# A change to a kernel

A Trainium2 kernel in Tile for eight cores. Each change is traced through the code before it is run; then its result is given, and at the end why.

## The reference

~~~python
import numpy as np
import jax
import jax.numpy as jnp
def _softmax(x, axis=-1):
    return jax.nn.softmax(x, axis=axis)
def _gelu(x):
    return jax.nn.gelu(x, approximate=True)
def _silu(x):
    return jax.nn.silu(x)
def _sigmoid(x):
    return jax.nn.sigmoid(x)
def _layernorm(x, axis=-1, eps=1e-05):
    m = jnp.mean(x, axis=axis, keepdims=True)
    v = jnp.var(x, axis=axis, keepdims=True)
    return (x - m) / jnp.sqrt(v + eps)
def _scatter_add(tgt, idx, src, axis=0):
    return tgt.at[idx].add(src)
def _segment_sum(src, seg, n):
    return jax.ops.segment_sum(src, seg, n)
kernel_name = 'mk_seq_preln_d1_jaxref_r4_a3904e'
def setup_float32(seed: int=0):
    np.random.seed(seed)
    _w = jnp.asarray
    def _L0_attn_setup():
        import jax, jax.numpy as jnp
        from jax import lax
        import numpy as np
        B, S, D = (4, 512, 256)
        D_INNER, D_STATE, D_CONV = (512, 16, 4)
        def silu(v):
            return v * jax.nn.sigmoid(v)
        key = jax.random.key(0)
        ks = jax.random.split(key, 7)
        return {'x': jax.random.normal(ks[0], (B, S, D), jnp.float32), 'w_in': jax.random.normal(ks[1], (D, 2 * D_INNER), jnp.float32) * 0.02, 'conv_w': jax.random.normal(ks[2], (D_INNER, 1, D_CONV), jnp.float32) * 0.1, 'conv_b': jax.random.normal(ks[3], (D_INNER,), jnp.float32) * 0.01, 'w_B': jax.random.normal(ks[4], (D_INNER, D_STATE), jnp.float32) * 0.02, 'w_C': jax.random.normal(ks[5], (D_STATE, D_INNER), jnp.float32) * 0.02, 'w_out': jax.random.normal(ks[6], (D_INNER, D), jnp.float32) * 0.02}
    _L0_attn_in = _L0_attn_setup()
    def _L0_ffn_setup():
        import jax, jax.numpy as jnp
        import numpy as np
        TOP_K = 2
        key = jax.random.key(0)
        ks = jax.random.split(key, 6)
        B, S, D, E = (8, 1024, 256, 8)
        s = 1.0 / np.sqrt(D)
        return {'x': jax.random.normal(ks[0], (B, S, D), dtype=jnp.float32), 'Wr': jax.random.normal(ks[1], (D, E), dtype=jnp.float32) * s, 'br': jnp.zeros((E,), dtype=jnp.float32), 'W1': jax.random.normal(ks[2], (E, D, D), dtype=jnp.float32) * s, 'b1': jnp.zeros((E, D), dtype=jnp.float32), 'W2': jax.random.normal(ks[3], (E, D, D), dtype=jnp.float32) * s, 'b2': jnp.zeros((E, D), dtype=jnp.float32)}
    _L0_ffn_in = _L0_ffn_setup()
    _d = {'L0_attn_x': _L0_attn_in['x'], 'L0_attn_w_in': _L0_attn_in['w_in'], 'L0_attn_conv_w': _L0_attn_in['conv_w'], 'L0_attn_conv_b': _L0_attn_in['conv_b'], 'L0_attn_w_B': _L0_attn_in['w_B'], 'L0_attn_w_C': _L0_attn_in['w_C'], 'L0_attn_w_out': _L0_attn_in['w_out'], 'L0_ffn_Wr': _L0_ffn_in['Wr'], 'L0_ffn_br': _L0_ffn_in['br'], 'L0_ffn_W1': _L0_ffn_in['W1'], 'L0_ffn_b1': _L0_ffn_in['b1'], 'L0_ffn_W2': _L0_ffn_in['W2'], 'L0_ffn_b2': _L0_ffn_in['b2']}
    _x0 = _d['L0_attn_x']
    _d['L0_attn_x'] = jax.random.normal(jax.random.fold_in(jax.random.key(0), 1), (8, 1024, 256), dtype=_x0.dtype)
    del _x0
    return _d
def reference_float32(L0_attn_x, L0_attn_w_in, L0_attn_conv_w, L0_attn_conv_b, L0_attn_w_B, L0_attn_w_C, L0_attn_w_out, L0_ffn_Wr, L0_ffn_br, L0_ffn_W1, L0_ffn_b1, L0_ffn_W2, L0_ffn_b2):
    def _L0_attn_ref(x, w_in, conv_w, conv_b, w_B, w_C, w_out):
        import jax, jax.numpy as jnp
        from jax import lax
        import numpy as np
        B, S, D = (4, 512, 256)
        D_INNER, D_STATE, D_CONV = (512, 16, 4)
        def silu(v):
            return v * jax.nn.sigmoid(v)
        d_inner = conv_w.shape[0]
        d_conv = conv_w.shape[2]
        xz = x @ w_in
        xp, z = jnp.split(xz, 2, axis=-1)
        xc = lax.conv_general_dilated(xp.transpose(0, 2, 1), conv_w, window_strides=(1,), padding=[(d_conv - 1, 0)], dimension_numbers=('NCH', 'OIH', 'NCH'), feature_group_count=d_inner)
        xc = (xc + conv_b[None, :, None]).transpose(0, 2, 1)
        xc = silu(xc)
        h0 = jnp.zeros((xc.shape[0], w_B.shape[1]), xc.dtype)
        def step(h, xt):
            h = h * 0.9 + 0.1 * (xt @ w_B)
            return (h, h @ w_C)
        _, ys = lax.scan(step, h0, xc.transpose(1, 0, 2))
        y = ys.transpose(1, 0, 2) * silu(z)
        return y @ w_out
    def _L0_ffn_ref(x, Wr, br, W1, b1, W2, b2):
        import jax, jax.numpy as jnp
        import numpy as np
        TOP_K = 2
        k = TOP_K
        scores0 = x[:, 0, :] @ Wr + br
        _, idx = jax.lax.top_k(scores0, k)
        W1g, b1g = (W1[idx], b1[idx])
        W2g, b2g = (W2[idx], b2[idx])
        h = jnp.einsum('bsd,bkde->bkse', x, W1g) + b1g[:, :, None, :]
        h = jax.nn.gelu(h, approximate=False)
        o = jnp.einsum('bkse,bkef->bksf', h, W2g) + b2g[:, :, None, :]
        return jnp.sum(o, axis=1) / k
    x = L0_attn_x
    x = x + _L0_attn_ref(_layernorm(x, axis=-1), L0_attn_w_in, L0_attn_conv_w, L0_attn_conv_b, L0_attn_w_B, L0_attn_w_C, L0_attn_w_out)
    x = x + _L0_ffn_ref(_layernorm(x, axis=-1), L0_ffn_Wr, L0_ffn_br, L0_ffn_W1, L0_ffn_b1, L0_ffn_W2, L0_ffn_b2)
    return x
_drawn_inputs = setup_float32
def setup_float32(seed=0):
    import zlib
    import numpy as np
    out = dict(_drawn_inputs(seed))
    spreads = {'L0_ffn_br': (0.0, 0.1), 'L0_ffn_b1': (0.0, 0.8), 'L0_ffn_b2': (0.0, 2.0)}
    factors = {'L0_attn_w_in': 8.0,
     'L0_attn_conv_w': 8.0,
     'L0_attn_conv_b': 8.0,
     'L0_attn_w_B': 8.0,
     'L0_attn_w_C': 8.0,
     'L0_attn_w_out': 8.0,
     'L0_ffn_Wr': 3.65,
     'L0_ffn_W1': 3.131,
     'L0_ffn_W2': 2.772}
    for name, (base, spread) in spreads.items():
        noise = np.random.default_rng([zlib.crc32(name.encode()), seed]).standard_normal(out[name].shape)
        drawn = base * np.exp(spread * noise) if base else spread * noise
        out[name] = jnp.asarray(drawn.astype(out[name].dtype))
    for name, factor in factors.items():
        out[name] = (out[name] * factor).astype(out[name].dtype)
    return out
def setup_inputs():
    return {k: jnp.asarray(v).astype(jnp.bfloat16) for k, v in setup_float32(0).items()}
def reference(**inputs):
    out = reference_float32(**{k: v.astype(jnp.float32) for k, v in inputs.items()})
    return jax.tree.map(lambda v: v.astype(jnp.bfloat16), out)
~~~

## The kernel

This version passes the check below.

~~~python
import numpy as np
import concourse.bass as bass
from concourse import mybir
from concourse.libnrt import (
    PhysicalAddress,
    get_dma_mask_from_physical,
    logical_to_physical_core_id,
)
F32 = mybir.dt.float32
BF = mybir.dt.bfloat16
U32 = mybir.dt.uint32
ALU = mybir.AluOpType
ACT = mybir.ActivationFunctionType
ENG = mybir.EngineType
S, D, DI, NS, NE = 1024, 256, 512, 16, 8
EPS = 1e-5
def input_shard_spec():
    return {"L0_attn_x": (("core_a", "core_b", "hbm"), None, None)}
def kernel(tc, ins, outs):
    nc = tc.nc
    x, w_in = ins["L0_attn_x"], ins["L0_attn_w_in"]
    conv_w, conv_b = ins["L0_attn_conv_w"], ins["L0_attn_conv_b"]
    w_B, w_C, w_out = ins["L0_attn_w_B"], ins["L0_attn_w_C"], ins["L0_attn_w_out"]
    Wr, br = ins["L0_ffn_Wr"], ins["L0_ffn_br"]
    W1, b1, W2, b2 = (ins["L0_ffn_" + n] for n in ("W1", "b1", "W2", "b2"))
    out = outs[0]
    ident_d = nc.inline_tensor(
        np.concatenate([np.eye(128), np.tile(np.eye(32), (4, 1))], axis=1).astype(np.float32),
        name="ident_tbl",
    )
    with (
        tc.tile_pool(name="const", bufs=1) as cp,
        tc.tile_pool(name="work", bufs=1) as wp,
        tc.tile_pool(name="small", bufs=2) as sp,
        tc.tile_pool(name="ps", bufs=8, space=bass.MemoryType.PSUM) as pp,
    ):
        def psum(dt=F32, n=512):
            return pp.tile([128, n], dt, name="ps", tag="ps")
        xs = [cp.tile([128, 2, D], BF, name=f"x{g}") for g in range(4)]
        xv = x[0].rearrange("(g p j) d -> g p j d", g=4, p=128)
        wi = cp.tile([128, 2, 2 * DI], BF, name="wi")
        wiv = w_in.rearrange("(k p) n -> p k n", p=128)
        nc.sync.dma_start(out=xs[0][:], in_=xv[0])
        nc.scalar.dma_start(out=xs[1][:], in_=xv[1])
        nc.sync.dma_start(out=wi[:, :, 0:DI], in_=wiv[:, :, 0:DI])
        nc.scalar.dma_start(out=wi[:, :, DI:], in_=wiv[:, :, DI:])
        nc.sync.dma_start(out=xs[2][:], in_=xv[2])
        nc.sync.dma_start(out=xs[3][:], in_=xv[3])
        ident_f = cp.tile([128, 160], F32, name="ident_f")
        nc.gpsimd.dma_start(out=ident_f[:], in_=ident_d[:])
        cw = cp.tile([128, 4, 4], BF, name="cw")
        nc.gpsimd.dma_start(out=cw[:], in_=conv_w.rearrange("(m p) o k -> p m (o k)", p=128))
        cb = cp.tile([128, 4], BF, name="cb")
        wB = cp.tile([128, 4, 32], BF, name="wB")
        nc.vector.memset(wB[:], 0.0)
        for m in range(4):
            ps_ = slice(32 * m, 32 * m + 32)
            nc.gpsimd.dma_start(
                out=cb[ps_, :],
                in_=conv_b[128 * m : 128 * m + 128].rearrange("(g i) -> i g", g=4),
                allow_slow_non_contiguous=True,
            )
            nc.gpsimd.dma_start(
                out=wB[ps_, :, 0:NS],
                in_=w_B[128 * m : 128 * m + 128, :].rearrange("(g i) s -> i g s", g=4),
            )
        wC = cp.tile([128, DI], BF, name="wC")
        nc.vector.memset(wC[:], 0.0)
        for q in range(4):
            nc.sync.dma_start(out=wC[32 * q : 32 * q + NS, :], in_=w_C[:, :])
        wo = cp.tile([128, 4, D], BF, name="wo")
        nc.sync.dma_start(out=wo[:], in_=w_out.rearrange("(m p) d -> p m d", p=128))
        wr = cp.tile([128, 2, NE], BF, name="wr")
        nc.sync.dma_start(out=wr[:], in_=Wr.rearrange("(k p) e -> p k e", p=128))
        brs = cp.tile([1, NE], BF, name="brs")
        nc.sync.dma_start(out=brs[:], in_=br[None, :])
        ident = cp.tile([128, 128], BF, name="ident")
        nc.vector.tensor_copy(ident[:], ident_f[:, 0:128])
        m32 = cp.tile([128, 32], BF, name="m32")
        nc.vector.tensor_copy(m32[:], ident_f[:, 128:160])
        cwf = cp.tile([128, 4, 4], F32, name="cwf")
        nc.vector.tensor_copy(cwf[:], cw[:])
        cbf = cp.tile([128, 4], F32, name="cbf")
        nc.vector.tensor_copy(cbf[:], cb[:])
        dg = cp.tile([128, 16, 32], BF, name="dg")
        for i in range(16):
            nc.vector.tensor_scalar(
                out=dg[:, i, :], in0=m32[:], scalar1=cwf[:, i // 4, i % 4 : i % 4 + 1],
                scalar2=None, op0=ALU.mult,
            )
        nhalf = cp.tile([128, 2], F32, name="nhalf")
        nc.vector.memset(nhalf[:], -0.5)
        decay = cp.tile([128, 512], F32, name="decay")
        nc.vector.memset(decay[:], 0.9)
        xnT = wp.tile([128, 2, S], BF, name="xnT")
        x1nT = wp.tile([128, 2, S], BF, name="x1nT")
        xpT = wp.tile([128, 4, S + 3], BF, name="xpT")
        nc.vector.memset(xpT[:, :, 0:3], 0.0)
        h = [wp.tile([128, 512], BF, name=f"h{i}") for i in range(2)]
        x1 = [wp.tile([128, 2, D], BF, name=f"x1_{g}") for g in range(4)]
        x1b = [wp.tile([128, 2, D], BF, name=f"x1b_{g}") for g in range(4)]
        w1s = wp.tile([128, 2, 2, D], BF, name="w1s")
        w2s = wp.tile([128, 2, 2, D], BF, name="w2s")
        b1s = wp.tile([128, 2, 2], BF, name="b1s")
        b2s = wp.tile([128, 2, D], BF, name="b2s")
        b2h = wp.tile([128, D], F32, name="b2h")
        mine = [wp.tile([128, 2, D], BF, name=f"mine{g}") for g in range(4)]
        recv = [wp.tile([128, 8, 2 * D], BF, name=f"recv{g}") for g in range(4)]
        def layernorm_T(src, dst, g):
            st = sp.tile([128, 2, 6], F32, name="st")
            mv = sp.tile([128, 2, 2], F32, name="mv")
            for j in range(2):
                nc.vector.bn_stats(out=st[:, j, :], in_=src[:, j, :])
            for j in range(2):
                nc.vector.bn_aggr(out=mv[:, j, :], in_=st[:, j, :])
            ve = sp.tile([128, 2], F32, name="ve")
            nc.vector.tensor_scalar(out=ve[:], in0=mv[:, :, 1], scalar1=EPS, scalar2=None, op0=ALU.add)
            rs = sp.tile([128, 2], F32, name="rs")
            nc.gpsimd.tensor_tensor(out=rs[:], in0=ve[:], in1=nhalf[:], op=ALU.pow)
            xn = sp.tile([128, 2, D], BF, name="xn")
            for j in range(2):
                nc.vector.tensor_scalar(
                    out=xn[:, j, :], in0=src[:, j, :], scalar1=mv[:, j, 0:1],
                    scalar2=rs[:, j : j + 1], op0=ALU.subtract, op1=ALU.mult,
                )
            pt = psum(BF, 1024)
            ptv = pt[:, 0:512].rearrange("p (k j c) -> p k j c", k=2, j=2)
            for j in range(2):
                for k in range(2):
                    nc.tensor.transpose(ptv[:, k, j, :], xn[:, j, 128 * k : 128 * k + 128], ident[:])
            for k in range(2):
                nc.vector.tensor_copy(
                    dst[:, k, 256 * g : 256 * g + 256].rearrange("p (c j) -> p c j", j=2),
                    ptv[:, k].rearrange("p j c -> p c j"),
                )
        def stage1(hf):
            for g in (2 * hf, 2 * hf + 1):
                layernorm_T(xs[g], xnT, g)
            t0 = 512 * hf
            sz = sp.tile([128, 4, 512], BF, name="sz")
            for m in range(4):
                ps = psum()
                for k in range(2):
                    nc.tensor.matmul(ps[:], wi[:, k, 128 * m : 128 * m + 128],
                                     xnT[:, k, t0 : t0 + 512], start=k == 0, stop=k == 1)
                nc.vector.tensor_copy(xpT[:, m, 3 + t0 : 3 + t0 + 512], ps[:])
            for m in range(4):
                ps = psum()
                for k in range(2):
                    nc.tensor.matmul(ps[:], wi[:, k, DI + 128 * m : DI + 128 * m + 128],
                                     xnT[:, k, t0 : t0 + 512], start=k == 0, stop=k == 1)
                nc.scalar.activation(sz[:, m, :], ps[:], ACT.Silu)
            cps = [psum() for _ in range(4)]
            for kk in range(4):
                for g in range(4):
                    for m in range(4):
                        r = slice(32 * g, 32 * g + 32)
                        nc.tensor.matmul(
                            cps[g][32 * m : 32 * m + 32, :], dg[r, 4 * m + kk, :],
                            xpT[r, m, t0 + kk : t0 + kk + 512], start=kk == 0, stop=kk == 3,
                        )
            xc = sp.tile([128, 4, 512], BF, name="xc")
            for g in range(4):
                nc.scalar.activation(xc[:, g, :], cps[g][:], ACT.Silu, bias=cbf[:, g : g + 1])
            ups = psum()
            for g in range(4):
                nc.tensor.matmul(ups[32 * g : 32 * g + 32, :], wB[:, g, :], xc[:, g, :], start=True, stop=True)
            nc.vector.tensor_tensor_scan(
                out=h[hf][:], data0=decay[:], data1=ups[:],
                initial=0.0 if hf == 0 else h[0][:, 511:512], op0=ALU.mult, op1=ALU.add,
            )
            yT = sp.tile([128, 4, 512], BF, name="yT")
            for m in range(4):
                ps = psum()
                nc.tensor.matmul(ps[:], wC[:, 128 * m : 128 * m + 128], h[hf][:], start=True, stop=True)
                nc.vector.scalar_tensor_tensor(
                    out=yT[:, m, :], in0=ps[:], scalar=0.1, in1=sz[:, m, :], op0=ALU.mult, op1=ALU.mult
                )
            for g in (2 * hf, 2 * hf + 1):
                ps = psum()
                for j in range(2):
                    for m in range(4):
                        yv = yT[:, m, 256 * (g % 2) : 256 * (g % 2) + 256].rearrange("p (c j) -> p j c", j=2)
                        nc.tensor.matmul(ps[:, 256 * j : 256 * j + 256], yv[:, j, :], wo[:, m, :],
                                         start=m == 0, stop=m == 3)
                nc.vector.tensor_tensor(
                    out=x1[g][:].rearrange("p j d -> p (j d)"), in0=ps[:],
                    in1=xs[g][:].rearrange("p j d -> p (j d)"), op=ALU.add,
                )
                layernorm_T(x1[g], x1nT, g)
        def route():
            ps = psum()
            for k in range(2):
                nc.tensor.matmul(ps[0:1, 0:NE], x1nT[:, k, 0:1], wr[:, k, :], start=k == 0, stop=k == 1)
            sc = sp.tile([1, NE], F32, name="sc")
            nc.vector.tensor_tensor(out=sc[:], in0=ps[0:1, 0:NE], in1=brs[:], op=ALU.add)
            mx = sp.tile([1, 8], F32, name="mx")
            ix = sp.tile([1, 8], U32, name="ix")
            nc.vector.max_with_indices(mx[:], ix[:], sc[:])
            for e in range(2):
                r = nc.sync.value_load(ix[0:1, e : e + 1], min_val=0, max_val=NE - 1)
                nc.sync.dma_start(out=w1s[:, e], in_=W1[bass.ds(r, 1)].rearrange("o (k p) n -> p (o k) n", p=128))
                nc.sync.dma_start(out=b1s[:, e], in_=b1[bass.ds(r, 1)].rearrange("o (m p) -> p (o m)", p=128),
                                  allow_slow_non_contiguous=True)
            for e in range(2):
                r = nc.gpsimd.value_load(ix[0:1, e : e + 1], min_val=0, max_val=NE - 1)
                nc.gpsimd.dma_start(out=w2s[:, e], in_=W2[bass.ds(r, 1)].rearrange("o (k p) n -> p (o k) n", p=128))
                nc.gpsimd.dma_start(out=b2s[:, e], in_=b2[bass.ds(r, 1)].to_broadcast([128, D]))
            nc.vector.tensor_tensor(out=b2h[:], in0=b2s[:, 0], in1=b2s[:, 1], op=ALU.add)
            nc.vector.tensor_scalar(out=b2h[:], in0=b2h[:], scalar1=0.5, scalar2=None, op0=ALU.mult)
        def stage2(hf, tcc):
            t0 = 512 * hf
            hT = sp.tile([128, 2, 2, 512], BF, name="hT")
            b1f = sp.tile([128, 2, 2], F32, name="b1f")
            nc.vector.tensor_copy(b1f[:], b1s[:])
            for e in range(2):
                for m in range(2):
                    ps = psum()
                    for k in range(2):
                        nc.tensor.matmul(ps[:], w1s[:, e, k, 128 * m : 128 * m + 128],
                                         x1nT[:, k, t0 : t0 + 512], start=k == 0, stop=k == 1)
                    nc.scalar.activation(hT[:, e, m, :], ps[:], ACT.Gelu, bias=b1f[:, e, m : m + 1])
            for g in (2 * hf, 2 * hf + 1):
                for j in range(2):
                    nc.gpsimd.tensor_tensor(out=x1b[g][:, j, :], in0=x1[g][:, j, :], in1=b2h[:], op=ALU.add)
                ps = psum()
                for j in range(2):
                    for e in range(2):
                        for k in range(2):
                            hv = hT[:, e, k, 256 * (g % 2) : 256 * (g % 2) + 256].rearrange("p (c j) -> p j c", j=2)
                            nc.tensor.matmul(ps[:, 256 * j : 256 * j + 256], hv[:, j, :], w2s[:, e, k, :],
                                             start=(e, k) == (0, 0), stop=(e, k) == (1, 1))
                nc.vector.scalar_tensor_tensor(
                    out=mine[g][:].rearrange("p j d -> p (j d)"), in0=ps[:], scalar=0.5,
                    in1=x1b[g][:].rearrange("p j d -> p (j d)"), op0=ALU.mult, op1=ALU.add,
                )
                send(g, tcc)
        ov = out.rearrange("b (g p j) d -> g p b (j d)", g=4, p=128)
        def send(g, tcc):
            mv_ = mine[g][:].rearrange("p j d -> p (j d)")
            for arm in tc.SwitchCoreId([ENG.Pool, ENG.SP], n=128):
                rank = arm.logical % 8
                root = logical_to_physical_core_id(arm.logical - rank, arm.node_id_4)
                pa = PhysicalAddress.from_phys(root, node_id=arm.pa.node_id)
                if rank:
                    tcc.remote_dma(
                        recv[g][:, rank, :], mv_, remote_sem=tcc.sems[g],
                        pid=pa.pnc, routing_id=pa.rid,
                        dma_engine_mask=get_dma_mask_from_physical(arm.pa.phys, root),
                    )
                else:
                    tcc.wait_entry_barrier(synchronizes=[])
                    total = 0
                    for r in range(1, 8):
                        src = logical_to_physical_core_id(arm.logical + r, arm.node_id_4)
                        total += get_dma_mask_from_physical(src, root).bit_count()
                    tcc.wait_inc(tcc.sems[g], total, acquire=[recv[g][:]])
                    nc.sync.dma_start(out=ov[g][:, 0, :], in_=mv_)
                    nc.sync.dma_start(out=ov[g][:, 1:8, :], in_=recv[g][:, 1:8, :])
        stage1(0)
        route()
        stage1(1)
        with tc.collective(replica_groups=[list(range(8))], shared_outs=[r[:] for r in recv], sems=4) as tcc:
            stage2(0, tcc)
            stage2(1, tcc)
~~~

## The check

Each version is built for the chip and then run in the instruction-level simulator with its race detector on. The run must end, and the outputs must be finite and agree with the reference within bounds. A version can fail by a data race, a semaphore race, a deadlock, NaN or inf, wrong values, a read of memory that it has not written, or a refusal by the build. The simulator fills memory that was never written with NaN and refuses most reads of bytes that still belong to an earlier tile. Tile gives a tile its slot at its first write; tiles of one tag take their slots in the order in which the code first writes them, while other ready work may be reordered; a deadlock over slots is found when the kernel is built.

## Change 1, to the kernel above

~~~diff
--- before.py
+++ after.py
@@ -1,4 +1,3 @@
-import numpy as np
 import concourse.bass as bass
 from concourse import mybir
 from concourse.libnrt import (
@@ -6,14 +5,19 @@
     get_dma_mask_from_physical,
     logical_to_physical_core_id,
 )
+from concourse.masks import make_identity
 F32 = mybir.dt.float32
+I32 = mybir.dt.int32
 BF = mybir.dt.bfloat16
 U32 = mybir.dt.uint32
 ALU = mybir.AluOpType
 ACT = mybir.ActivationFunctionType
+AX = mybir.AxisListType
 ENG = mybir.EngineType
 S, D, DI, NS, NE = 1024, 256, 512, 16, 8
 EPS = 1e-5
+RSQRT_SEED = 0x5F3759DF
+CHUNKS = [(0, 1), (2, 3)]
 def input_shard_spec():
     return {"L0_attn_x": (("core_a", "core_b", "hbm"), None, None)}
 def kernel(tc, ins, outs):
@@ -24,174 +28,234 @@
     Wr, br = ins["L0_ffn_Wr"], ins["L0_ffn_br"]
     W1, b1, W2, b2 = (ins["L0_ffn_" + n] for n in ("W1", "b1", "W2", "b2"))
     out = outs[0]
-    ident_d = nc.inline_tensor(
-        np.concatenate([np.eye(128), np.tile(np.eye(32), (4, 1))], axis=1).astype(np.float32),
-        name="ident_tbl",
-    )
+    chunk_of = {g: c for c, gs in enumerate(CHUNKS) for g in gs}
+    NC = len(CHUNKS)
+    width = [256 * len(gs) for gs in CHUNKS]
     with (
         tc.tile_pool(name="const", bufs=1) as cp,
-        tc.tile_pool(name="work", bufs=1) as wp,
-        tc.tile_pool(name="small", bufs=2) as sp,
+        tc.tile_pool(name="small", bufs=4) as sp,
         tc.tile_pool(name="ps", bufs=8, space=bass.MemoryType.PSUM) as pp,
     ):
         def psum(dt=F32, n=512):
             return pp.tile([128, n], dt, name="ps", tag="ps")
-        xs = [cp.tile([128, 2, D], BF, name=f"x{g}") for g in range(4)]
+        def ctile(shape, dt, name):
+            return cp.tile(shape, dt, name=name)
+        recv = [ctile([128, 8, 2 * D], BF, f"recv{g}") for g in range(4)]
+        xs = [ctile([128, 2, D], BF, f"x{g}") for g in range(4)]
+        wi = [ctile([128, 2, DI], BF, f"wi{i}") for i in range(2)]
+        cw = ctile([128, 4, 4], BF, "cw")
+        cb16 = ctile([16, 32], BF, "cb16")
+        wB = ctile([128, 4, 32], BF, "wB")
+        wC = ctile([128, DI], BF, "wC")
+        wo = ctile([128, 4, D], BF, "wo")
+        wr = ctile([128, 2, NE], BF, "wr")
+        brs = ctile([1, NE], BF, "brs")
+        ident = ctile([128, 128], BF, "ident")
+        m32 = ctile([128, 32], BF, "m32")
+        cbf = ctile([128, 4], F32, "cbf")
+        dg = ctile([128, 16, 32], BF, "dg")
+        nhalf = ctile([128, 2], F32, "nhalf")
+        decay = ctile([128, 512], F32, "decay")
+        warm = ctile([128, 512], BF, "warm")
+        ones = ctile([128, 128], BF, "ones")
+        xnT = [ctile([128, 2, w], BF, f"xnT{c}") for c, w in enumerate(width)]
+        x1nT = [ctile([128, 2, w], BF, f"x1nT{c}") for c, w in enumerate(width)]
+        xpT = [[ctile([128, w + 3], BF, f"xpT{c}_{m}") for m in range(4)] for c, w in enumerate(width)]
+        sz = [[ctile([128, w], BF, f"sz{c}_{m}") for m in range(4)] for c, w in enumerate(width)]
+        xc = [[ctile([128, w], BF, f"xc{c}_{m}") for m in range(4)] for c, w in enumerate(width)]
+        yT = [[ctile([128, 256], BF, f"yT{g}_{m}") for m in range(4)] for g in range(4)]
+        hT = [[ctile([128, w], BF, f"hT{c}_{i}") for i in range(4)] for c, w in enumerate(width)]
+        h = [ctile([128, w], BF, f"h{c}") for c, w in enumerate(width)]
+        x1 = [ctile([128, 2, D], BF, f"x1_{g}") for g in range(4)]
+        mine = [ctile([128, 2, D], BF, f"mine{g}") for g in range(4)]
+        w1s = [ctile([128, 2, D], BF, f"w1s{e}") for e in range(2)]
+        w2s = [ctile([128, 2, D], BF, f"w2s{e}") for e in range(2)]
+        b12 = ctile([128, 2 * D], BF, "b12")
+        b1f = ctile([128, 2, 2], F32, "b1f")
+        st = [ctile([128, 2, 6], F32, f"st{i}") for i in range(8)]
+        mv = [ctile([128, 2, 2], F32, f"mv{i}") for i in range(8)]
+        rs = [ctile([128, 2], F32, f"rs{i}") for i in range(8)]
+        xn = [ctile([128, 2, D], BF, f"xn{i}") for i in range(8)]
+        cps, sbank, ups = {}, {}, {}
         xv = x[0].rearrange("(g p j) d -> g p j d", g=4, p=128)
-        wi = cp.tile([128, 2, 2 * DI], BF, name="wi")
         wiv = w_in.rearrange("(k p) n -> p k n", p=128)
-        nc.sync.dma_start(out=xs[0][:], in_=xv[0])
-        nc.scalar.dma_start(out=xs[1][:], in_=xv[1])
-        nc.sync.dma_start(out=wi[:, :, 0:DI], in_=wiv[:, :, 0:DI])
-        nc.scalar.dma_start(out=wi[:, :, DI:], in_=wiv[:, :, DI:])
-        nc.sync.dma_start(out=xs[2][:], in_=xv[2])
-        nc.sync.dma_start(out=xs[3][:], in_=xv[3])
-        ident_f = cp.tile([128, 160], F32, name="ident_f")
-        nc.gpsimd.dma_start(out=ident_f[:], in_=ident_d[:])
-        cw = cp.tile([128, 4, 4], BF, name="cw")
-        nc.gpsimd.dma_start(out=cw[:], in_=conv_w.rearrange("(m p) o k -> p m (o k)", p=128))
-        cb = cp.tile([128, 4], BF, name="cb")
-        wB = cp.tile([128, 4, 32], BF, name="wB")
-        nc.vector.memset(wB[:], 0.0)
-        for m in range(4):
-            ps_ = slice(32 * m, 32 * m + 32)
-            nc.gpsimd.dma_start(
-                out=cb[ps_, :],
-                in_=conv_b[128 * m : 128 * m + 128].rearrange("(g i) -> i g", g=4),
-                allow_slow_non_contiguous=True,
+        def loads():
+            nc.sync.dma_start(out=xs[0][:], in_=xv[0])
+            nc.scalar.dma_start(out=xs[1][:], in_=xv[1])
+            nc.sync.dma_start(out=wi[0][:], in_=wiv[:, :, 0:DI])
+            nc.scalar.dma_start(out=wi[1][:], in_=wiv[:, :, DI:])
+            nc.sync.dma_start(out=cw[:], in_=conv_w.rearrange("(m p) o k -> p m (o k)", p=128))
+            nc.sync.dma_start(out=xs[2][:], in_=xv[2])
+            nc.sync.dma_start(out=xs[3][:], in_=xv[3])
+            nc.sync.dma_start(out=cb16[:], in_=conv_b.rearrange("(r i) -> r i", i=32))
+            for m in range(4):
+                nc.sync.dma_start(
+                    out=wB[32 * m : 32 * m + 32, :, 0:NS],
+                    in_=w_B[128 * m : 128 * m + 128, :].rearrange("(g i) s -> i g s", g=4),
+                )
+            for q in range(4):
+                nc.sync.dma_start(out=wC[32 * q : 32 * q + NS, :], in_=w_C[:, :])
+            nc.sync.dma_start(out=wo[:], in_=w_out.rearrange("(m p) d -> p m d", p=128))
+            nc.sync.dma_start(out=wr[:], in_=Wr.rearrange("(k p) e -> p k e", p=128))
+            nc.sync.dma_start(out=brs[:], in_=br[None, :])
+        def setup():
+            nc.vector.memset(warm[:], 0.0)
+            nc.vector.memset(wB[:], 0.0)
+            nc.vector.memset(nhalf[:], -0.5)
+            nc.vector.memset(wC[:], 0.0)
+            nc.vector.memset(decay[:], 0.9)
+            nc.vector.memset(ones[:], 1.0)
+            nc.vector.memset(b12[:], 0.0)
+            make_identity(nc, ident[:])
+            for m in range(4):
+                nc.vector.memset(xpT[0][m][:, 0:3], 0.0)
+            with nc.allow_low_precision("0/1 mask"):
+                nc.vector.tensor_reduce(
+                    out=m32[:], in_=ident[:].rearrange("p (q c) -> p c q", q=4), axis=AX.X, op=ALU.add
+                )
+        def warmup(n):
+            ps = psum()
+            for _ in range(n):
+                nc.tensor.matmul(ps[:], warm[:, 0:128], warm[:], start=True, stop=True)
+        def diag():
+            nc.gpsimd.tensor_tensor(
+                out=dg[:], in0=m32[:].unsqueeze(1).to_broadcast([128, 16, 32]),
+                in1=cw[:].rearrange("p m k -> p (m k)").unsqueeze(2).to_broadcast([128, 16, 32]),
+                op=ALU.mult,
             )
-            nc.gpsimd.dma_start(
-                out=wB[ps_, :, 0:NS],
-                in_=w_B[128 * m : 128 * m + 128, :].rearrange("(g i) s -> i g s", g=4),
-            )
-        wC = cp.tile([128, DI], BF, name="wC")
-        nc.vector.memset(wC[:], 0.0)
-        for q in range(4):
-            nc.sync.dma_start(out=wC[32 * q : 32 * q + NS, :], in_=w_C[:, :])
-        wo = cp.tile([128, 4, D], BF, name="wo")
-        nc.sync.dma_start(out=wo[:], in_=w_out.rearrange("(m p) d -> p m d", p=128))
-        wr = cp.tile([128, 2, NE], BF, name="wr")
-        nc.sync.dma_start(out=wr[:], in_=Wr.rearrange("(k p) e -> p k e", p=128))
-        brs = cp.tile([1, NE], BF, name="brs")
-        nc.sync.dma_start(out=brs[:], in_=br[None, :])
-        ident = cp.tile([128, 128], BF, name="ident")
-        nc.vector.tensor_copy(ident[:], ident_f[:, 0:128])
-        m32 = cp.tile([128, 32], BF, name="m32")
-        nc.vector.tensor_copy(m32[:], ident_f[:, 128:160])
-        cwf = cp.tile([128, 4, 4], F32, name="cwf")
-        nc.vector.tensor_copy(cwf[:], cw[:])
-        cbf = cp.tile([128, 4], F32, name="cbf")
-        nc.vector.tensor_copy(cbf[:], cb[:])
-        dg = cp.tile([128, 16, 32], BF, name="dg")
-        for i in range(16):
-            nc.vector.tensor_scalar(
-                out=dg[:, i, :], in0=m32[:], scalar1=cwf[:, i // 4, i % 4 : i % 4 + 1],
-                scalar2=None, op0=ALU.mult,
-            )
-        nhalf = cp.tile([128, 2], F32, name="nhalf")
-        nc.vector.memset(nhalf[:], -0.5)
-        decay = cp.tile([128, 512], F32, name="decay")
-        nc.vector.memset(decay[:], 0.9)
-        xnT = wp.tile([128, 2, S], BF, name="xnT")
-        x1nT = wp.tile([128, 2, S], BF, name="x1nT")
-        xpT = wp.tile([128, 4, S + 3], BF, name="xpT")
-        nc.vector.memset(xpT[:, :, 0:3], 0.0)
-        h = [wp.tile([128, 512], BF, name=f"h{i}") for i in range(2)]
-        x1 = [wp.tile([128, 2, D], BF, name=f"x1_{g}") for g in range(4)]
-        x1b = [wp.tile([128, 2, D], BF, name=f"x1b_{g}") for g in range(4)]
-        w1s = wp.tile([128, 2, 2, D], BF, name="w1s")
-        w2s = wp.tile([128, 2, 2, D], BF, name="w2s")
-        b1s = wp.tile([128, 2, 2], BF, name="b1s")
-        b2s = wp.tile([128, 2, D], BF, name="b2s")
-        b2h = wp.tile([128, D], F32, name="b2h")
-        mine = [wp.tile([128, 2, D], BF, name=f"mine{g}") for g in range(4)]
-        recv = [wp.tile([128, 8, 2 * D], BF, name=f"recv{g}") for g in range(4)]
-        def layernorm_T(src, dst, g):
-            st = sp.tile([128, 2, 6], F32, name="st")
-            mv = sp.tile([128, 2, 2], F32, name="mv")
-            for j in range(2):
-                nc.vector.bn_stats(out=st[:, j, :], in_=src[:, j, :])
-            for j in range(2):
-                nc.vector.bn_aggr(out=mv[:, j, :], in_=st[:, j, :])
+        def conv_bias():
+            ps = psum()
+            for m in range(4):
+                nc.tensor.matmul(ps[32 * m : 32 * m + 32, 0:4], cb16[:, :], ident[0:16, 4 * m : 4 * m + 4],
+                                 start=True, stop=True)
+            nc.vector.tensor_copy(cbf[:], ps[:, 0:4])
+        def ln_stats(src, i):
+            for j in range(2):
+                nc.vector.bn_stats(out=st[i][:, j, :], in_=src[:, j, :])
+            for j in range(2):
+                nc.vector.bn_aggr(out=mv[i][:, j, :], in_=st[i][:, j, :])
+        def rstd_pool(i):
             ve = sp.tile([128, 2], F32, name="ve")
-            nc.vector.tensor_scalar(out=ve[:], in0=mv[:, :, 1], scalar1=EPS, scalar2=None, op0=ALU.add)
-            rs = sp.tile([128, 2], F32, name="rs")
-            nc.gpsimd.tensor_tensor(out=rs[:], in0=ve[:], in1=nhalf[:], op=ALU.pow)
-            xn = sp.tile([128, 2, D], BF, name="xn")
+            nc.vector.tensor_scalar(out=ve[:], in0=mv[i][:, :, 1], scalar1=EPS, scalar2=None, op0=ALU.add)
+            nc.gpsimd.tensor_tensor(out=rs[i][:], in0=ve[:], in1=nhalf[:], op=ALU.pow)
+        def rstd_newton(i):
+            ve = sp.tile([128, 2], F32, name="ve")
+            t = sp.tile([128, 2], F32, name="nt")
+            y = rs[i]
+            nc.vector.tensor_scalar(out=ve[:], in0=mv[i][:, :, 1], scalar1=EPS, scalar2=None, op0=ALU.add)
+            nc.vector.tensor_scalar(out=t[:].bitcast(I32), in0=ve[:].bitcast(I32), scalar1=1, scalar2=None,
+                                    op0=ALU.logical_shift_right)
+            nc.vector.tensor_scalar(out=y[:].bitcast(I32), in0=t[:].bitcast(I32), scalar1=-1,
+                                    scalar2=RSQRT_SEED, op0=ALU.mult, op1=ALU.add)
+            for _ in range(3):
+                nc.vector.scalar_tensor_tensor(out=t[:], in0=y[:], scalar=-0.5, in1=y[:], op0=ALU.mult, op1=ALU.mult)
+                nc.vector.tensor_tensor(out=t[:], in0=t[:], in1=ve[:], op=ALU.mult)
+                nc.vector.scalar_tensor_tensor(out=y[:], in0=t[:], scalar=1.5, in1=y[:], op0=ALU.add, op1=ALU.mult)
+        def ln_apply(src, i):
             for j in range(2):
                 nc.vector.tensor_scalar(
-                    out=xn[:, j, :], in0=src[:, j, :], scalar1=mv[:, j, 0:1],
-                    scalar2=rs[:, j : j + 1], op0=ALU.subtract, op1=ALU.mult,
-                )
-            pt = psum(BF, 1024)
-            ptv = pt[:, 0:512].rearrange("p (k j c) -> p k j c", k=2, j=2)
-            for j in range(2):
-                for k in range(2):
-                    nc.tensor.transpose(ptv[:, k, j, :], xn[:, j, 128 * k : 128 * k + 128], ident[:])
+                    out=xn[i][:, j, :], in0=src[:, j, :], scalar1=mv[i][:, j, 0:1],
+                    scalar2=rs[i][:, j : j + 1], op0=ALU.subtract, op1=ALU.mult,
+                )
+        def ln_apply_pool(src, i):
+            nmr = sp.tile([128, 2], F32, name="nmr")
+            nc.vector.scalar_tensor_tensor(out=nmr[:], in0=mv[i][:, :, 0], scalar=-1.0, in1=rs[i][:],
+                                           op0=ALU.mult, op1=ALU.mult)
+            for j in range(2):
+                nc.gpsimd.tensor_scalar(
+                    out=xn[i][:, j, :], in0=src[:, j, :], scalar1=rs[i][:, j : j + 1],
+                    scalar2=nmr[:, j : j + 1], op0=ALU.mult, op1=ALU.add,
+                )
+        def transposes(dst, g, i, engines):
+            off = 256 * CHUNKS[chunk_of[g]].index(g)
             for k in range(2):
-                nc.vector.tensor_copy(
-                    dst[:, k, 256 * g : 256 * g + 256].rearrange("p (c j) -> p c j", j=2),
-                    ptv[:, k].rearrange("p j c -> p c j"),
-                )
-        def stage1(hf):
-            for g in (2 * hf, 2 * hf + 1):
-                layernorm_T(xs[g], xnT, g)
-            t0 = 512 * hf
-            sz = sp.tile([128, 4, 512], BF, name="sz")
+                pt = psum(BF, 1024)
+                for j in range(2):
+                    nc.tensor.transpose(pt[:, 128 * j : 128 * j + 128], xn[i][:, j, 128 * k : 128 * k + 128], ident[:])
+                d_ = dst[chunk_of[g]][:, k, off : off + 256].rearrange("p (c j) -> p c j", j=2)
+                s_ = pt[:, 0:256].rearrange("p (j c) -> p c j", j=2)
+                if engines[k] == "v":
+                    nc.vector.tensor_copy(d_, s_)
+                else:
+                    nc.scalar.copy(d_, s_)
+        def xp(c, engines):
+            w = width[c]
             for m in range(4):
                 ps = psum()
                 for k in range(2):
-                    nc.tensor.matmul(ps[:], wi[:, k, 128 * m : 128 * m + 128],
-                                     xnT[:, k, t0 : t0 + 512], start=k == 0, stop=k == 1)
-                nc.vector.tensor_copy(xpT[:, m, 3 + t0 : 3 + t0 + 512], ps[:])
+                    nc.tensor.matmul(ps[:, 0:w], wi[0][:, k, 128 * m : 128 * m + 128], xnT[c][:, k, :],
+                                     start=k == 0, stop=k == 1)
+                if c:
+                    nc.gpsimd.tensor_copy(xpT[c][m][:, 0:3], xpT[c - 1][m][:, width[c - 1] : width[c - 1] + 3])
+                if engines[m] == "v":
+                    nc.vector.tensor_copy(xpT[c][m][:, 3 : 3 + w], ps[:, 0:w])
+                else:
+                    nc.scalar.copy(xpT[c][m][:, 3 : 3 + w], ps[:, 0:w])
+        def zz(c):
+            w = width[c]
             for m in range(4):
                 ps = psum()
                 for k in range(2):
-                    nc.tensor.matmul(ps[:], wi[:, k, DI + 128 * m : DI + 128 * m + 128],
-                                     xnT[:, k, t0 : t0 + 512], start=k == 0, stop=k == 1)
-                nc.scalar.activation(sz[:, m, :], ps[:], ACT.Silu)
-            cps = [psum() for _ in range(4)]
+                    nc.tensor.matmul(ps[:, 0:w], wi[1][:, k, 128 * m : 128 * m + 128], xnT[c][:, k, :],
+                                     start=k == 0, stop=k == 1)
+                nc.scalar.activation(sz[c][m][:], ps[:, 0:w], ACT.Silu)
+        def conv(c):
+            w = width[c]
+            cps[c] = [psum() for _ in range(4)]
             for kk in range(4):
                 for g in range(4):
                     for m in range(4):
                         r = slice(32 * g, 32 * g + 32)
                         nc.tensor.matmul(
-                            cps[g][32 * m : 32 * m + 32, :], dg[r, 4 * m + kk, :],
-                            xpT[r, m, t0 + kk : t0 + kk + 512], start=kk == 0, stop=kk == 3,
+                            cps[c][g][32 * m : 32 * m + 32, 0:w], dg[r, 4 * m + kk, :],
+                            xpT[c][m][r, kk : kk + w], start=kk == 0, stop=kk == 3,
                         )
-            xc = sp.tile([128, 4, 512], BF, name="xc")
+        def xc_silu(c):
+            w = width[c]
             for g in range(4):
-                nc.scalar.activation(xc[:, g, :], cps[g][:], ACT.Silu, bias=cbf[:, g : g + 1])
-            ups = psum()
+                nc.scalar.activation(xc[c][g][:], cps[c][g][:, 0:w], ACT.Silu, bias=cbf[:, g : g + 1])
+        def bmm(c):
+            w = width[c]
+            ups[c] = psum()
             for g in range(4):
-                nc.tensor.matmul(ups[32 * g : 32 * g + 32, :], wB[:, g, :], xc[:, g, :], start=True, stop=True)
+                nc.tensor.matmul(ups[c][32 * g : 32 * g + 32, 0:w], wB[:, g, :], xc[c][g][:], start=True, stop=True)
+        def scan(c):
+            w = width[c]
             nc.vector.tensor_tensor_scan(
-                out=h[hf][:], data0=decay[:], data1=ups[:],
-                initial=0.0 if hf == 0 else h[0][:, 511:512], op0=ALU.mult, op1=ALU.add,
+                out=h[c][:], data0=decay[:, 0:w], data1=ups[c][:, 0:w],
+                initial=h[c - 1][:, width[c - 1] - 1 : width[c - 1]] if c else 0.0, op0=ALU.mult, op1=ALU.add,
             )
-            yT = sp.tile([128, 4, 512], BF, name="yT")
-            for m in range(4):
-                ps = psum()
-                nc.tensor.matmul(ps[:], wC[:, 128 * m : 128 * m + 128], h[hf][:], start=True, stop=True)
+        def cmm(c):
+            w = width[c]
+            sbank[c] = [psum() for _ in range(4)]
+            for m in range(4):
+                nc.tensor.matmul(sbank[c][m][:, 0:w], wC[:, 128 * m : 128 * m + 128], h[c][:], start=True, stop=True)
+        def gate(c, g):
+            off = 256 * CHUNKS[c].index(g)
+            for m in range(4):
                 nc.vector.scalar_tensor_tensor(
-                    out=yT[:, m, :], in0=ps[:], scalar=0.1, in1=sz[:, m, :], op0=ALU.mult, op1=ALU.mult
-                )
-            for g in (2 * hf, 2 * hf + 1):
-                ps = psum()
-                for j in range(2):
-                    for m in range(4):
-                        yv = yT[:, m, 256 * (g % 2) : 256 * (g % 2) + 256].rearrange("p (c j) -> p j c", j=2)
-                        nc.tensor.matmul(ps[:, 256 * j : 256 * j + 256], yv[:, j, :], wo[:, m, :],
-                                         start=m == 0, stop=m == 3)
-                nc.vector.tensor_tensor(
-                    out=x1[g][:].rearrange("p j d -> p (j d)"), in0=ps[:],
-                    in1=xs[g][:].rearrange("p j d -> p (j d)"), op=ALU.add,
-                )
-                layernorm_T(x1[g], x1nT, g)
+                    out=yT[g][m][:], in0=sbank[c][m][:, off : off + 256], scalar=0.1,
+                    in1=sz[c][m][:, off : off + 256], op0=ALU.mult, op1=ALU.mult,
+                )
+        def outp(g):
+            ps = psum()
+            for j in range(2):
+                for m in range(4):
+                    yv = yT[g][m][:].rearrange("p (c j) -> p j c", j=2)
+                    nc.tensor.matmul(ps[:, 256 * j : 256 * j + 256], yv[:, j, :], wo[:, m, :],
+                                     start=m == 0, stop=m == 3)
+            nc.vector.tensor_tensor(
+                out=x1[g][:].rearrange("p j d -> p (j d)"), in0=ps[:],
+                in1=xs[g][:].rearrange("p j d -> p (j d)"), op=ALU.add,
+            )
+        def ln2(g):
+            ln_stats(x1[g], 4 + g)
+            rstd_pool(4 + g)
+            ln_apply(x1[g], 4 + g)
         def route():
             ps = psum()
             for k in range(2):
-                nc.tensor.matmul(ps[0:1, 0:NE], x1nT[:, k, 0:1], wr[:, k, :], start=k == 0, stop=k == 1)
+                nc.tensor.matmul(ps[0:1, 0:NE], x1nT[0][:, k, 0:1], wr[:, k, :], start=k == 0, stop=k == 1)
             sc = sp.tile([1, NE], F32, name="sc")
             nc.vector.tensor_tensor(out=sc[:], in0=ps[0:1, 0:NE], in1=brs[:], op=ALU.add)
             mx = sp.tile([1, 8], F32, name="mx")
@@ -199,67 +263,122 @@
             nc.vector.max_with_indices(mx[:], ix[:], sc[:])
             for e in range(2):
                 r = nc.sync.value_load(ix[0:1, e : e + 1], min_val=0, max_val=NE - 1)
-                nc.sync.dma_start(out=w1s[:, e], in_=W1[bass.ds(r, 1)].rearrange("o (k p) n -> p (o k) n", p=128))
-                nc.sync.dma_start(out=b1s[:, e], in_=b1[bass.ds(r, 1)].rearrange("o (m p) -> p (o m)", p=128),
-                                  allow_slow_non_contiguous=True)
+                nc.sync.dma_start(out=w1s[e][:], in_=W1[bass.ds(r, 1)].rearrange("o (k p) n -> p (o k) n", p=128))
+                nc.sync.dma_start(out=b12[e : e + 1, 0:D], in_=b1[bass.ds(r, 1)])
             for e in range(2):
                 r = nc.gpsimd.value_load(ix[0:1, e : e + 1], min_val=0, max_val=NE - 1)
-                nc.gpsimd.dma_start(out=w2s[:, e], in_=W2[bass.ds(r, 1)].rearrange("o (k p) n -> p (o k) n", p=128))
-                nc.gpsimd.dma_start(out=b2s[:, e], in_=b2[bass.ds(r, 1)].to_broadcast([128, D]))
-            nc.vector.tensor_tensor(out=b2h[:], in0=b2s[:, 0], in1=b2s[:, 1], op=ALU.add)
-            nc.vector.tensor_scalar(out=b2h[:], in0=b2h[:], scalar1=0.5, scalar2=None, op0=ALU.mult)
-        def stage2(hf, tcc):
-            t0 = 512 * hf
-            hT = sp.tile([128, 2, 2, 512], BF, name="hT")
-            b1f = sp.tile([128, 2, 2], F32, name="b1f")
-            nc.vector.tensor_copy(b1f[:], b1s[:])
+                nc.gpsimd.dma_start(out=w2s[e][:], in_=W2[bass.ds(r, 1)].rearrange("o (k p) n -> p (o k) n", p=128))
+                nc.gpsimd.dma_start(out=b12[e : e + 1, D:], in_=b2[bass.ds(r, 1)])
+        def b1_bias():
+            ps = psum()
+            for m in range(2):
+                nc.tensor.matmul(ps[:, 2 * m : 2 * m + 2], b12[:, 128 * m : 128 * m + 128], ident[:, 0:2],
+                                 start=True, stop=True)
+            nc.vector.tensor_copy(b1f[:].rearrange("p m e -> p (m e)"), ps[:, 0:4])
+        def ffn1(c):
+            w = width[c]
             for e in range(2):
                 for m in range(2):
                     ps = psum()
                     for k in range(2):
-                        nc.tensor.matmul(ps[:], w1s[:, e, k, 128 * m : 128 * m + 128],
-                                         x1nT[:, k, t0 : t0 + 512], start=k == 0, stop=k == 1)
-                    nc.scalar.activation(hT[:, e, m, :], ps[:], ACT.Gelu, bias=b1f[:, e, m : m + 1])
-            for g in (2 * hf, 2 * hf + 1):
-                for j in range(2):
-                    nc.gpsimd.tensor_tensor(out=x1b[g][:, j, :], in0=x1[g][:, j, :], in1=b2h[:], op=ALU.add)
-                ps = psum()
-                for j in range(2):
-                    for e in range(2):
-                        for k in range(2):
-                            hv = hT[:, e, k, 256 * (g % 2) : 256 * (g % 2) + 256].rearrange("p (c j) -> p j c", j=2)
-                            nc.tensor.matmul(ps[:, 256 * j : 256 * j + 256], hv[:, j, :], w2s[:, e, k, :],
-                                             start=(e, k) == (0, 0), stop=(e, k) == (1, 1))
-                nc.vector.scalar_tensor_tensor(
-                    out=mine[g][:].rearrange("p j d -> p (j d)"), in0=ps[:], scalar=0.5,
-                    in1=x1b[g][:].rearrange("p j d -> p (j d)"), op0=ALU.mult, op1=ALU.add,
-                )
-                send(g, tcc)
+                        nc.tensor.matmul(ps[:, 0:w], w1s[e][:, k, 128 * m : 128 * m + 128], x1nT[c][:, k, :],
+                                         start=k == 0, stop=k == 1)
+                    nc.scalar.activation(hT[c][2 * e + m][:], ps[:, 0:w], ACT.Gelu, bias=b1f[:, m, e : e + 1])
+        def ffn2(g):
+            c = chunk_of[g]
+            off = 256 * CHUNKS[c].index(g)
+            ps = psum()
+            for j in range(2):
+                nc.tensor.matmul(ps[:, 256 * j : 256 * j + 256], ones[:], b12[:, D:], start=True, stop=False)
+                for e in range(2):
+                    for k in range(2):
+                        hv = hT[c][2 * e + k][:, off : off + 256].rearrange("p (c j) -> p j c", j=2)
+                        nc.tensor.matmul(ps[:, 256 * j : 256 * j + 256], hv[:, j, :], w2s[e][:, k, :],
+                                         start=False, stop=(e, k) == (1, 1))
+            nc.vector.scalar_tensor_tensor(
+                out=mine[g][:].rearrange("p j d -> p (j d)"), in0=ps[:], scalar=0.5,
+                in1=x1[g][:].rearrange("p j d -> p (j d)"), op0=ALU.mult, op1=ALU.add,
+            )
         ov = out.rearrange("b (g p j) d -> g p b (j d)", g=4, p=128)
-        def send(g, tcc):
-            mv_ = mine[g][:].rearrange("p j d -> p (j d)")
+        def send(gs, tcc):
             for arm in tc.SwitchCoreId([ENG.Pool, ENG.SP], n=128):
                 rank = arm.logical % 8
                 root = logical_to_physical_core_id(arm.logical - rank, arm.node_id_4)
                 pa = PhysicalAddress.from_phys(root, node_id=arm.pa.node_id)
-                if rank:
-                    tcc.remote_dma(
-                        recv[g][:, rank, :], mv_, remote_sem=tcc.sems[g],
-                        pid=pa.pnc, routing_id=pa.rid,
-                        dma_engine_mask=get_dma_mask_from_physical(arm.pa.phys, root),
-                    )
-                else:
+                if not rank:
                     tcc.wait_entry_barrier(synchronizes=[])
-                    total = 0
-                    for r in range(1, 8):
-                        src = logical_to_physical_core_id(arm.logical + r, arm.node_id_4)
-                        total += get_dma_mask_from_physical(src, root).bit_count()
-                    tcc.wait_inc(tcc.sems[g], total, acquire=[recv[g][:]])
-                    nc.sync.dma_start(out=ov[g][:, 0, :], in_=mv_)
-                    nc.sync.dma_start(out=ov[g][:, 1:8, :], in_=recv[g][:, 1:8, :])
-        stage1(0)
-        route()
-        stage1(1)
+                for g in gs:
+                    mv_ = mine[g][:].rearrange("p j d -> p (j d)")
+                    if rank:
+                        tcc.remote_dma(
+                            recv[g][:, rank, :], mv_, remote_sem=tcc.sems[g],
+                            pid=pa.pnc, routing_id=pa.rid,
+                            dma_engine_mask=get_dma_mask_from_physical(arm.pa.phys, root),
+                        )
+                    else:
+                        total = 0
+                        for r in range(1, 8):
+                            src = logical_to_physical_core_id(arm.logical + r, arm.node_id_4)
+                            total += get_dma_mask_from_physical(src, root).bit_count()
+                        tcc.wait_inc(tcc.sems[g], total, acquire=[recv[g][:]])
+                        nc.sync.dma_start(out=ov[g][:, 0, :], in_=mv_)
+                        nc.sync.dma_start(out=ov[g][:, 1:8, :], in_=recv[g][:, 1:8, :])
         with tc.collective(replica_groups=[list(range(8))], shared_outs=[r[:] for r in recv], sems=4) as tcc:
-            stage2(0, tcc)
-            stage2(1, tcc)
+            with tc.manual_schedule(engines={ENG.PE, ENG.DVE, ENG.Activation, ENG.Pool, ENG.SP}):
+                loads()
+                setup()
+                warmup(10)
+                for g in (0, 1):
+                    ln_stats(xs[g], g)
+                    rstd_pool(g)
+                for g in (0, 1):
+                    ln_apply(xs[g], g)
+                    transposes(xnT, g, g, "va")
+                diag()
+                conv_bias()
+                xp(0, "avav")
+                for g in (2, 3):
+                    ln_stats(xs[g], g)
+                    rstd_pool(g)
+                zz(0)
+                for g in (2, 3):
+                    ln_apply(xs[g], g)
+                conv(0)
+                for g in (2, 3):
+                    transposes(xnT, g, g, "vv")
+                xc_silu(0)
+                xp(1, "vvvv")
+                bmm(0)
+                scan(0)
+                zz(1)
+                cmm(0)
+                gate(0, 0)
+                gate(0, 1)
+                conv(1)
+                outp(0)
+                ln2(0)
+                outp(1)
+                transposes(x1nT, 0, 4, "vv")
+                route()
+                xc_silu(1)
+                bmm(1)
+                scan(1)
+                ln2(1)
+                transposes(x1nT, 1, 5, "vv")
+                cmm(1)
+                gate(1, 2)
+                gate(1, 3)
+                b1_bias()
+                ffn1(0)
+                outp(2)
+                ln2(2)
+                ffn2(0)
+                outp(3)
+                ffn2(1)
+                transposes(x1nT, 2, 6, "va")
+                ln2(3)
+                transposes(x1nT, 3, 7, "va")
+                ffn1(1)
+                ffn2(2)
+                ffn2(3)
+                send((0, 1, 2, 3), tcc)
~~~

### Trace

1. The hunks, in order:
   - Imports: `make_identity`, `I32`, `AX`, `RSQRT_SEED` and `CHUNKS = [(0, 1), (2, 3)]` arrive; numpy and the inline identity table go.
   - Pools: `work` is gone, `small` has 4 buffers, and PSUM tag `ps` still has 8. Most buffers become single const tiles, per chunk (width 512) or per group.
   - `loads()` holds the input DMAs, including those into `wB` and `wC`. `setup()` holds the memsets, the identity and `m32`.
   - New helpers: `warmup`, `diag` (Pool), `conv_bias` (PE), LN pieces indexed 0..7, `transposes`, `xp`, `zz`, `conv`, `xc_silu`, `bmm`, `scan`, `cmm`, `gate`, `outp`.
   - `route`, `b1_bias`, `ffn1`, `ffn2`: biases go through `b12`, with `ones` for the b2 sum.
   - `send` takes all four groups, with one entry barrier on the root.
   - The body becomes a written order under `tc.manual_schedule` inside the collective.

2. Space. Per partition: `recv` 32 KiB; `xs`, `wi`, `xnT`, `x1nT`, `x1`, `mine` about 4 KiB each; `xpT`, `sz`, `xc`, `yT`, `hT`, `xn` about 8 KiB each; the rest under 20 KiB. That is roughly 125 KiB, far below the 208 KiB usable.

3. PSUM slots. Can 8 slots lock up under a fixed order? First writes run: warmup 1, transposes 4, conv_bias 1, `xp(0)` 4, `zz(0)` 4. Each is evacuated by an instruction written before the next batch. `conv(0)` then holds 4 slots until `xc_silu(0)`, and the four transpose tiles of groups 2 and 3 fit in the other 4, each evacuated on DVE. `cmm(0)` holds 4 until `gate(0, 0)` and `gate(0, 1)`, both written before `conv(1)`. `conv(1)` holds 4 across `outp(0)`, `outp(1)`, two transposes and `route()`, each of which frees its own tile in written order. `cmm(1)` is freed by its two gates before `b1_bias()`. No tile needs a release written later than its own need, so no slot cycle appears.

4. `conv_bias`. `cb16[r, i]` is conv_b[32r+i]. The matmul gives `ps[32m+i, g]` = `cb16[4m+g, i]` = conv_b[128m+32g+i]. `cps[g]` partition 32m+i is the channel 128m+32g+i, so `cbf[:, g]` fits. The four starts write four different quadrants, and `ps[:, 0:4]` is wholly written before its copy.

5. `diag`. `m32[p, c]` sums `ident[p, 32q+c]` over q, giving 1 where p%32 equals c. The product with `cw[p, m, k]` lands at `dg[:, 4m+k, :]`, the index that `conv` reads. All operands are in SBUF, so Pool may read them. The bf16 reduction is wrapped in `nc.allow_low_precision`.

6. Conv history. For c=0, columns 0:3 come from the memset of `xpT[0][m]`. For c=1, Pool copies columns 512:515 of `xpT[0][m]`, which are tokens 509..511. Tap kk=3 reads columns 3..514, the last column of the tile. Nothing is unwritten or out of bounds.

7. FFN biases. `b12` is zeroed in `setup()`, and `route()` later writes rows 0 and 1, so memset comes before data there. `b1_bias` gives `ps[p, 2m+e]` = b1 of expert e at 128m+p, matching `b1f[:, m, e]`. `ones.T @ b12[:, D:]` adds both b2 rows to every output row, and the factor 0.5 halves them. In `ffn2` the j=1 start clears the bank's bits after the j=0 group has finished; the Trainium skill (PSUM page) says `first_mm` clears bits and not data, so the j=0 sums stay.

8. `wB`, given that `b12` depends on memset-then-data. Who writes last before `bmm(0)` reads? The body begins:
   `loads()`
   `setup()`
   `loads()` issues, for m=0..3, `nc.sync.dma_start(out=wB[32 * m : 32 * m + 32, :, 0:NS], ...)`. The last trip, m=3, fills partitions 96..127. Then `setup()` issues `nc.vector.memset(wB[:], 0.0)` over all 128 partitions and all 4×32 columns. The old code had the memset ahead of the DMA loop; here the two are swapped.

9. Could the memset land first all the same, since DVE is idle while the DMA is in flight? Both are writes to one tile. Tile derives a write-after-write edge from the order in which the instructions are written, so the memset waits for the four DMAs. A manual order over engines does not turn that edge round: in the printed text the memset comes later. It is therefore an ordered overwrite and not a race. No later line writes `wB`, so it is zero in every element at `bmm(0)` and `bmm(1)`.

10. `wC` has the same shape. Four DMAs `out=wC[32 * q : 32 * q + NS, :]` are in `loads()`, and `nc.vector.memset(wC[:], 0.0)` follows in `setup()`. It too is all zero when `cmm` reads it. The other memset targets (`warm`, `nhalf`, `decay`, `ones`, `b12`, `xpT` columns) are not loaded in `loads()`.

11. The consequence by numbers. `ups[c]` = 0, and `scan` with decay 0.9 and initial 0.0 gives `h[0]` = `h[1]` = 0. `sbank` = 0, so `yT` = 0·0.1·`sz` = 0, and `outp` adds 0: `x1[g]` equals `xs[g]`. The whole attention branch vanishes. The reference scales `w_in`, the conv weights, `w_B`, `w_C` and `w_out` by 8, so the lost term is not small. The FFN then normalises x instead of x plus attention, and the router may also choose other experts. Everything stays finite: variances of the random x are near 1, and no division by zero arises.

12. Does the swap make a wait cycle? The memset waits on SP-queue DMAs, and none of those waits on DVE. DVE is only delayed. Later, Pool's `pow` waits on DVE and DVE's `ln_apply` waits on Pool, in consistent written order.

13. `send`. For each g, the ranks other than 0 write `recv[g][:, rank, :]` and the root waits for the same mask-bit total per semaphore as before. The four semaphores are distinct. The root's barrier stands ahead of the loop and nothing after it is needed by a sender. How `SwitchCoreId` behaves inside `manual_schedule` is not printed; no printed line speaks against it.

14. Weighing. The one certain fault, on every schedule, is the zeroing of `wB` and `wC` after their loads; either alone removes the attention term. No illegal operand, slot cycle or unwritten read was found that would stop the run earlier. The remaining uncertainty is in builder parts not printed, such as `make_identity` and `manual_schedule`. The forecast is a run that ends with finite but wrong outputs.

Verdict before the run: it gives wrong values (chance of passing: 4 in 100).

### Result

The version gave wrong values.

~~~text
AssertionError: relative error 1.008040e+00 > 2e-2
assert 1.0080400898765507 < 0.02
~~~

## Trying a fix

Steps 8 to 11 found it. Relative error 1.008040e+00 against the bound 2e-2 fits a lost attention branch: `wB` and `wC` are zeroed after their loads. Writing `setup()` before `loads()` restores zero padding first and data second in both tiles, without touching either helper.

~~~diff
--- before.py
+++ after.py
@@ -326,6 +326,6 @@
         with tc.collective(replica_groups=[list(range(8))], shared_outs=[r[:] for r in recv], sems=4) as tcc:
             with tc.manual_schedule(engines={ENG.PE, ENG.DVE, ENG.Activation, ENG.Pool, ENG.SP}):
+                setup()
                 loads()
-                setup()
                 warmup(10)
                 for g in (0, 1):
~~~

The write-after-write edges now make the eight DMAs into `wB` and `wC` wait for their memsets, so the weights survive and the padding stays zero. Nothing in `setup()` reads a loaded tile, and no slot is added, so no wait cycle arises. The other memset targets are untouched by `loads()`. A second numeric fault could have been hidden, but the bias layouts, conv history and token interleave check out. Chance of passing: 93 in 100.

The patched version passed the check.

The run confirms that with `setup()` written first the outputs meet the bounds; the patched version was not run on a chip. The patch cures the fault: the memsets now precede the data in the program itself. The printed code shows no other tile written by both helpers.

## Why change 1 failed

The deciding rule is that, of two writes to the same bytes of a tile, the one later in code order wins. It comes from the code and from Tile's dependency tracking, which makes the later write wait for the earlier. The old kernel was protected by writing each memset before its DMA loop. A chip would be harmed too (not run): the ordered overwrite is the program itself.

The trace in hindsight. The forecast was right, and by the real cause. Step 8 decided it, by asking who writes `wB` last before `bmm(0)`; steps 9 and 10 settled that the overwrite is ordered and that `wC` shares it; step 11 carried the zeros to `x1[g]`.

One wording in step 3 is false and changes nothing: it says that each of the first PSUM tiles is evacuated, but no instruction reads the tile of `warmup`, which is free after its last matmul.

The patched version settles the doubts over `make_identity`, `manual_schedule` and `SwitchCoreId` inside it, which steps 13 and 14 left to unprinted lines, as far as the check goes. It also bears out the conclusions of steps 3 to 7 for the simulator. Step 12 concerns the failing order, and the failing run itself bears it out, since it ended and its values were compared.

To carry over. When a change gathers memsets into one helper and loads into another, check for every tile that both touch that the whole-tile memset is written before the partial DMA that fills it.
